# A change to a kernel

A Trainium2 kernel in Tile. Each change is traced through the code before it is run; then its result is given, and at the end why.

## The inputs

From the reference program:

~~~python
kernel_name = 'mk_recurrent_d4_jaxref_r8_ff26d2'
~~~

The reference program's inputs, by name, type and shape:

~~~text
L0_attn_x: float32 [2, 1024, 128]
L0_attn_Wq: float32 [128, 1024]
L0_attn_bq: float32 [1024]
L0_attn_Wk: float32 [128, 256]
L0_attn_bk: float32 [256]
L0_attn_Wv: float32 [128, 256]
L0_attn_bv: float32 [256]
L0_attn_Wo: float32 [1024, 128]
L0_attn_bo: float32 [128]
L0_ffn_Wr: float32 [128, 8]
L0_ffn_W1: float32 [8, 128, 512]
L0_ffn_b1: float32 [8, 512]
L0_ffn_W2: float32 [8, 512, 128]
L0_ffn_b2: float32 [8, 128]
L1_attn_W_K: float32 [16, 64, 128]
L1_attn_W_Q: float32 [16, 64, 128]
L1_attn_W_V: float32 [16, 64, 128]
L1_attn_W_O: float32 [128, 1024]
L1_ffn_Wr: float32 [128, 8]
L1_ffn_Wg: float32 [8, 128, 64]
L1_ffn_Wu: float32 [8, 128, 64]
L1_ffn_Wd: float32 [8, 64, 128]
L1_ffn_Sg: float32 [128, 128]
L1_ffn_Su: float32 [128, 128]
L1_ffn_Sd: float32 [128, 128]
L1_ffn_expert_bias: float32 [8]
L2_attn_w_qkv: float32 [128, 1536]
L2_attn_b_qkv: float32 [1536]
L2_attn_w_fc: float32 [512, 128]
L2_attn_b_fc: float32 [128]
L2_attn_gamma: float32 [128]
L2_attn_beta: float32 [128]
L2_ffn_w1_w: float32 [512, 128]
L2_ffn_w1_s: float32 [512]
L2_ffn_w2_w: float32 [512, 128]
L2_ffn_w2_s: float32 [512]
L2_ffn_h1_w: float32 [512, 512]
L2_ffn_h1_s: float32 [512]
L2_ffn_h2_w: float32 [512, 512]
L2_ffn_h2_s: float32 [512]
L2_ffn_w3_w: float32 [128, 512]
L2_ffn_w3_s: float32 [128]
L3_attn_Wq: float32 [128, 1024]
L3_attn_Wkv: float32 [128, 64]
L3_attn_null_kv: float32 [64]
L3_attn_Wout: float32 [1024, 128]
L3_ffn_Wr: float32 [128, 8]
L3_ffn_br: float32 [8]
L3_ffn_W1: float32 [8, 128, 512]
L3_ffn_b1: float32 [8, 512]
L3_ffn_W2: float32 [8, 512, 128]
L3_ffn_b2: float32 [8, 128]
~~~

## The kernel

This version passes the check below. Parts that the changes do not touch are left out, as marked.

~~~python
from contextlib import ExitStack
import concourse.bass as bass
import concourse.tile as tile
from concourse import mybir
from concourse._compat import with_exitstack
from concourse.masks import make_identity
F32 = mybir.dt.float32
F32R = mybir.dt.float32r
BF = mybir.dt.bfloat16
F16 = mybir.dt.float16
I32 = mybir.dt.int32
U32 = mybir.dt.uint32
AF = mybir.ActivationFunctionType
ALU = mybir.AluOpType
AX = mybir.AxisListType
# ... lines 16 to 18 left out
T = B * S
NT = T // 128
P = 128
BIG = 1.0e30
ORDER = ((0, 1, 2, 3), (4, 0, 5, 1, 6, 2, 7, 3))
def f(ap):
    return ap.bitcast(F32)
# ... lines 26 to 33 left out
class Arena:
# ... lines 35 to 45 left out
    def get(self, shape, dt=F32, at=None):
        n = 1
        for s in shape[1:]:
            n *= s
        words = n if dt in (F32, F32R, I32, U32) else (n + 1) // 2
        n = (words + 7) // 8 * 8
        slot = next(q for q in at or sorted(self.tiles)
                    if self.tiles[q][1] == (dt is F32R) and self.top[q] + n <= self.SLOTS[q])
        v = self.tiles[slot][0][:shape[0], self.top[slot]:self.top[slot] + words]
        self.top[slot] += n
        if dt is not F32:
            v = v.bitcast(dt)
        if len(shape) > 2:
            names = "abc"[:len(shape) - 1]
            v = v.rearrange(f"p ({' '.join(names)}) -> p {' '.join(names)}", **dict(zip(names[1:], shape[2:])))
        return v
    def pair(self, shape, at=None):
        return self.get(shape, F32R, at), self.get(shape, F32R, at)
class K:
    LAG = 1
    EARLY = 1.3
    def __init__(self, tc, ctx):
# ... lines 68 to 75 left out
        self.x, self.g = t("x", [P, NT, D]), t("g", [P, NT, D])
# ... lines 77 to 82 left out
        self.V = Ring([t(f"V{i}", [P, 8, P]) for i in range(3)])
# ... lines 84 to 92 left out
        self.ar = Arena(e("arena"))
# ... lines 94 to 105 left out
    def bank(self, n=512, p=P, kind="pj"):
        t = self.banks[kind].tile([P, 512], F32, name=kind, tag="bank")
        return t[:p, :n]
# ... lines 109 to 113 left out
    def consts(self):
        nc, const = self.nc, self.const
        self.ident = const.tile([P, P], F32, name="ident")
        make_identity(nc, self.ident)
        self.minus = const.tile([P, P], F32R, name="minus")
        nc.scalar.mul(self.minus, self.ident, -1.0)
        self.tri = const.tile([P, 512], BF, name="tri")
        nc.gpsimd.memset(self.tri, 0.0)
        nc.gpsimd.affine_select(out=self.tri[:, 384:512], in_=self.tri[:, 384:512], pattern=[[-1, P]],
                                compare_op=ALU.is_ge, fill=-BIG, base=0, channel_multiplier=1)
# ... lines 124 to 128 left out
        self.low = const.tile([P, 1], F32, name="low")
# ... lines 130 to 132 left out
        for par in range(2):
            for h in range(2):
                for o, v in ((0, -1.0), (4, 1.0)):
                    nc.gpsimd.affine_select(out=s[:, :, par, :], in_=s[:, :, par, :], pattern=[[-8, 4], [0, 64]],
                                            compare_op=ALU.not_equal, fill=v, base=-32 * par - 64 * h - o,
                                            channel_multiplier=1)
# ... lines 139 to 142 left out
        for o in range(4, 8):
            nc.gpsimd.affine_select(out=l[:, :, o], in_=l[:, :, o], pattern=[[-8, 16]],
                                    compare_op=ALU.not_equal, fill=1.0, base=-o, channel_multiplier=1)
        nc.vector.tensor_reduce(self.low, l, AX.XY, ALU.add)
# ... lines 147 to 150 left out
    def split_to(self, hi, lo, src, hi_eng="a", lo_eng="v"):
        nc = self.nc
        if hi_eng == "a":
            nc.scalar.copy(hi, src)
# ... lines 155 to 163 left out
    def spread(plan, thunks, n0, n1):
        total = sum(w for _, w in thunks) or 1
        done = 0.0
        for t, w in thunks:
            plan.setdefault(n0 + min(n1 - n0 - 1, int((done + w / 2) / total * (n1 - n0))), []).append((t, w))
            done += w
    @staticmethod
    def weave(main, *others):
        n = sum(s[1] for s in main) or 1
        st = [[0, 0.0, sum(s[1] for s in l) or 1] for l, _ in others]
# ... lines 174 to 183 left out
        for (l, _), q in zip(others, st):
# ... lines 185 to 188 left out
        st = self.sp.tile([P, 8, 6], F32, name="nst", bufs=1)
# ... lines 190 to 197 left out
    def layernorm(self, b, keep):
        nc, x, xT = self.nc, self.x, self.xT
        st = {}
        def half(c):
# ... lines 202 to 209 left out
            for i in range(4):
                nc.tensor.transpose(ps[:, i * P:(i + 1) * P], self.ln[:, i, :], self.ident)
            cols = slice(i0 * P, i0 * P + 512)
            self.split_to(xT[0][:, cols], xT[1][:, cols], ps)
        return [(lambda: half(0), 3), (lambda: half(1), 3)]
# ... lines 215 to 221 left out
    def q_pair(self, proj, low, rest):
        nc = self.nc
        QA = [self.QA.next() for _ in range(2)]
        QB = [self.QB.next() for _ in range(2)]
        def part(h):
            src = proj(h)
            A, B = QA[h], QB[h]
            nc.scalar.copy(A[0:64, 0, :], src[0:64])
            nc.scalar.copy(A[64:128, 1, :], src[64:128])
            if low:
                nc.scalar.copy(A[0:64, 1, :], src[64:128])
# ... lines 233 to 235 left out
            for p in range(2):
                r = slice(64 * p, 64 * p + 64)
                if rest == "t":
                    nc.tensor.matmul(src[r], self.minus[r, r], A[r, p, :], start=False, stop=True, skip_group_check=True)
                    nc.scalar.copy(B[0:64, p, :], src[r])
# ... lines 241 to 244 left out
    def k_one(self, KA, KB, proj):
        nc = self.nc
        def part(h):
            src = proj(h)
            cols = slice(h * 512, h * 512 + 512)
            nc.scalar.copy(KA[0:64, cols], src[0:64])
            nc.scalar.copy(KB[0:64, cols], src[0:64])
            nc.vector.tensor_tensor(KA[64:128, cols], src[0:64], f(KA[0:64, cols]), ALU.subtract)
        return [(lambda h=h: part(h), 1.8) for h in range(2)]
    def k_two(self, KA, KB, proj):
        nc = self.nc
        def part(h):
            src = proj(h)
            cols = slice(h * 512, h * 512 + 512)
            nc.scalar.copy(KA[0][0:64, cols], src[0:64])
            nc.scalar.copy(KA[1][64:128, cols], src[64:128])
# ... lines 261 to 265 left out
    def max_pass(self, QA, QB, KH, null=None):
        nc = self.nc
        M = self.sp.tile([P, 2, 8], F32, name="M")
        def one(i, par):
            k, r = KH[par]
            lhsT = QA[i // 4][r:r + 64, par, (i % 4) * P:(i % 4 + 1) * P]
            init = -BIG if null is None else null[0][:, par, i:i + 1]
            acc = M[:, par, i:i + 1]
            n = (i + 1) * P
            if n > 512:
# ... lines 276 to 278 left out
                nc.vector.tensor_reduce(m0, a, AX.X, ALU.max)
                if null is not None:
# ... lines 281 to 286 left out
            junk = self.sp.tile([P, 512], BF, name="junk", bufs=1)
            nc.vector.tensor_tensor_reduce(junk[:, :w], a, self.tri[:, 512 - w:512], 1.0, init,
                                           ALU.add, ALU.max, acc)
        st = {}
        def rows():
# ... lines 292 to 294 left out
            if null is not None:
# ... lines 296 to 300 left out
        def spread():
            t = self.bank(P, p=16)
            nc.tensor.transpose(t, f(st["r"]).rearrange("p r h i -> p (r h i)"), self.ident)
# ... lines 304 to 314 left out
        def weights():
            _, pn, sums, c = null
            t = self.bank(P, p=64)
            nc.tensor.transpose(t, st["N"], self.ident)
            NM = self.sp.tile([64, P], F32, name="NN", tag="NM")
            nc.vector.tensor_copy(NM, t)
            for par in range(2):
# ... lines 322 to 325 left out
                for half in range(2):
                    r0 = 64 * half + 32 * par + 8 * c
                    i0 = 8 * par + 4 * half
                    for r in (r0, r0 + 4):
                        nc.sync.dma_start(out=sums[r:r + 1, :].rearrange("o (i q) -> o i q", q=P), in_=NM[i0:i0 + 4])
        post = [] if null is None else [(parts, 1), (lambda: None, 1), (weights, 0.3)]
# ... lines 332 to 334 left out
    def attn_steps(self, c, pro, zT, SUM):
        nc = self.nc
        QA, QB, KA, KB, V, null = (pro[k] for k in ("QA", "QB", "KA", "KB", "V", "null"))
        shared = len(KA) == 1
        accs = [None, None]
        st = {}
        def scores(half, kc):
            o = max(0, P * kc - 512 * half)
            n = 512 - o
            kk = slice(kc * P, kc * P + P)
            p = st[half, kc] = self.pp.tile([P, 2, 512], F32, name="Pt")
            if shared and n <= 256:
                s = self.bank(2 * n, kind="sc").rearrange("p (h n) -> p h n", h=2)
                nc.tensor.matmul(s, KA[0][:, kk], QA[half][:, :, o:], start=True, stop=False)
                nc.tensor.matmul(s, KB[0][0:65, kk], QB[half][0:65, :, o:], start=False, stop=True)
                nc.scalar.activation(p[:, :, o:], s, AF.Exp, scale=0.125)
            else:
                for par in range(2):
                    s = self.bank(n, kind="sc")
                    nc.tensor.matmul(s, KA[par % len(KA)][:, kk], QA[half][:, par, o:], start=True, stop=False)
                    nc.tensor.matmul(s, KB[par % len(KB)][0:65, kk], QB[half][0:65, par, o:], start=False, stop=True)
                    nc.scalar.activation(p[:, par, o:], s, AF.Exp, scale=0.125)
            if kc >= 4 * half:
                nc.gpsimd.affine_select(out=p[:, :, o:o + P], in_=p[:, :, o:o + P], pattern=[[0, 2], [1, P]],
                                        compare_op=ALU.is_ge, fill=0.0, base=0, channel_multiplier=-1)
        def values(half, kc):
            order = ORDER[half]
            n = order.index(kc)
            if n == 0:
                st["z"] = self.acc.tile([P, 512], F32, name="z", tag="z")
                accs[half] = self.ap_.tile([P, 2, 512], F32, name="A")
            z, A, p = st["z"], accs[half], st[half, kc]
            o = max(0, P * kc - 512 * half)
            last = n == len(order) - 1
            for par in range(2):
                nc.tensor.matmul(z[64 * par:64 * par + 64, o:], V[par](kc), p[:, par, o:],
                                 start=(n == 0), stop=(last and null is None), skip_group_check=null is not None)
            if last and null is not None:
                nc.tensor.matmul(z, null[1], null[0][:, 512 * half:512 * half + 512],
                                 start=False, stop=True, skip_group_check=True)
            if last:
                nc.scalar.copy(zT[:, 512 * half:512 * half + 512], z)
            if n == 1:
                first = st[half, order[0]]
# ... lines 379 to 383 left out
        def sums():
            for half in range(2):
                for par in range(2):
                    r = 64 * half + 32 * par
                    nc.tensor.matmul(SUM[r:r + 32, :], self.E[:, 24 - 8 * c:56 - 8 * c], accs[half][:, par, :],
# ... lines 389 to 391 left out
        def step(n):
            if n < len(idx):
                scores(*idx[n])
            if n >= lag:
                values(*idx[n - lag])
# ... lines 397 to 399 left out
    def attn_finish(self, g, zT, SUM, Wo, bo, nsum):
        nc = self.nc
        st = {}
        def recip():
            R = self.pp.tile([P, 2, 512], F32, name="R", tag="Pt")
            if nsum is not None:
                nc.vector.tensor_tensor(R[:, 0, :], nsum, SUM, ALU.add)
            for q in range(4):
                cols = slice(q * P, q * P + P)
                nc.vector.reciprocal(R[:, 0, cols], (SUM if nsum is None else R[:, 0, :])[:, cols])
# ... lines 410 to 412 left out
            nc.vector.scalar_tensor_tensor(st["r"], R[:, 0, :], self.low, f(h), ALU.mult, ALU.subtract)
        def scale(half, c):
            rows = slice(64 * half, 64 * half + 64)
            cols = slice(512 * half, 512 * half + 512)
# ... lines 417 to 419 left out
        def proj(half, i):
            if i == 0:
                st["o"] = self.bank()
            for c in range(4):
                nc.tensor.matmul(st["o"][:, i * P:(i + 1) * P], zT[c][:, (4 * half + i) * P:(4 * half + i + 1) * P],
                                 Wo[:, c, :], start=(c == 0), stop=(c == 3))
            if i == 3:
                o = st["o"].rearrange("p (i d) -> p i d", d=P)
                s = self.s[:, 4 * half:4 * half + 4, :]
                if g == 1:
                    nc.vector.tensor_tensor(s, s, o, ALU.add)
                elif bo is not None:
                    nc.vector.tensor_tensor(s, o, bo.to_broadcast((P, 4, P)), ALU.add)
                else:
                    nc.scalar.copy(s, o)
        th = []
        for half in range(2):
            th += [(lambda h=half, c=c: scale(h, c), 0.4) for c in range(4)]
            th += [(lambda h=half, i=i: proj(h, i), 0.9) for i in range(4)]
        return [(recip, 2)], th
    def gate(self, b):
        nc = self.nc
        def half(h):
# ... lines 443 to 446 left out
        return [(lambda: half(0), 1), (lambda: half(1), 1)]
# ... lines 448 to 450 left out
    def prologue(self, n):
# ... lines 452 to 454 left out
        same = lambda i: i in self.jobs and self.jobs[i][0] is L
        if same(n + 1):
            prep = L.prep(*self.jobs[n + 1][1:])
            early = L.early(*self.jobs[n + 1][1:])
        if same(n + 2):
            load = [(lambda: L.load(*self.jobs[n + 2][1:]), 0)]
        return (p["k"] + p["m0"],
                p["q1"] + prep + p["m1"] + p["rows"] + (p["more"] or [(lambda: None, 1.5)]) + load + early + p["spread"])
    def job(self, n, side, after=([], [])):
# ... lines 464 to 470 left out
        self.zs.append(zT)
# ... lines 472 to 477 left out
    def logits(self, L, w, tiles, bias):
        nc, xT = self.nc, self.xT
        n = len(tiles)
        ps = self.bank(8 * n)
# ... lines 482 to 484 left out
        ps = ps.rearrange("p (n e) -> p n e", e=8)
        if bias is None:
            nc.vector.tensor_copy(L, ps)
        else:
            nc.vector.tensor_tensor(L, ps, bias.to_broadcast((P, n, 8)), ALU.add)
        return L
    def softmax8(self, p, L, m):
        nc = self.nc
        sh = tuple(L.shape)
        nc.vector.tensor_reduce(m[:, :, 0], L, AX.X, ALU.max)
        nc.vector.tensor_tensor(p, L, m.to_broadcast(sh), ALU.subtract)
        nc.scalar.activation(p, p, AF.Exp)
        nc.vector.tensor_reduce(m[:, :, 0], p, AX.X, ALU.add)
        nc.vector.reciprocal(m, m)
        nc.vector.tensor_tensor(p, p, m.to_broadcast(sh), ALU.mult)
    def top2(self, V, vals, hots, W, b):
        nc = self.nc
        sh = tuple(V.shape)
        for j in range(2):
            m, h = vals[j], hots[j]
            nc.vector.tensor_reduce(m[:, :, 0], V, AX.X, ALU.max)
            nc.vector.tensor_tensor(h, V, m.to_broadcast(sh), ALU.is_equal)
            nc.vector.tensor_tensor(h, h, self.prefer.to_broadcast(sh), ALU.mult)
            nc.vector.tensor_reduce(b[:, :, 0], h, AX.X, ALU.max)
            nc.vector.tensor_tensor(h, h, b.to_broadcast(sh), ALU.is_equal)
            if j == 0:
                nc.vector.scalar_tensor_tensor(W, h, -BIG, V, ALU.mult, ALU.add)
                V = W
        return vals, hots
class Layer0:
# ... lines 515 to 518 left out
    def begin(self):
        k, nc, ar = self.k, self.k.nc, self.k.ar
        Wq, bq, Wk, bk, Wv, bv, Wo, bo, rope = self.a
        self.cs = ar.get([P, 2, S], at="b")
        self.t, self.ts = (Ring([ar.get([P, 512], at="c") for _ in range(2)]) for _ in range(2))
# ... lines 524 to 533 left out
        nc.scalar.dma_start(out=self.bvb[:, 0, :], in_=row(bv).to_broadcast((P, 256)))
        nc.scalar.dma_start(out=self.bob[:, 0, :], in_=row(bo).to_broadcast((P, P)))
        self.bo = self.bob
    def load(self, b, c):
# ... lines 538 to 542 left out
        if kh is not None:
# ... lines 544 to 559 left out
    def prep(self, b, c):
        k = self.k
        r = self.raw.pop((b, c))
        th = []
        for n, ring in (("q", k.qw), ("k", k.kw), ("v", k.vw)):
            if n in r:
# ... lines 566 to 569 left out
                th.append((lambda n=n, w=w: k.split_to(*w, r[n], "a", "p"), 0.3))
# ... lines 571 to 578 left out
        st = {}
# ... lines 580 to 593 left out
        th, self.q = self.rotary(b, self.w["q"], self.bq[:, c:c + 1])
# ... lines 595 to 597 left out
    def prologue(self, b, c):
        k, nc = self.k, self.k.nc
        more = []
        if c % 4 == 0:
            V, wv = k.V.next(), self.w["v"]
            self.V = V
            def vproj(j):
# ... lines 605 to 609 left out
                nc.vector.tensor_tensor(V[:, 4 * j:4 * j + 4, :], ps.rearrange("p (i d) -> p i d", d=P),
                                        self.bvb[:, :, vc].to_broadcast((P, 4, P)), ALU.add)
            more = [(lambda j=j: vproj(j), 1.3) for j in range(2)]
# ... lines 613 to 616 left out
        if kh is not None:
# ... lines 618 to 621 left out
            if (b, c) == (0, 0):
                self.K = K
                q = [[k1[0], more[0], q[0], k2[0], self.q1, k1[1], more[1]], [q[1], k2[1]]]
                k2, more = [None] * 2, []
        if (b, c) != (0, 0):
            q = [[q[0]] + [t for t in k1[:1] if t], [q[1]] + [t for t in k1[1:] if t]]
        KA, KB = self.K
        m0, m1, rows, spread = k.max_pass(QA, QB, [(KA[0:64], 0)] * 2)
        V = self.V
        vs = [lambda kc: V[:, kc, 64 * (h % 2):64 * (h % 2) + 64] for p in range(2)]
        p = {"QA": QA, "QB": QB, "KA": [KA], "KB": [KB], "V": vs, "null": None, "k": q[0], "q1": q[1],
             "m0": m0, "m1": m1 + [t for t in k2 if t], "rows": rows, "spread": spread, "more": more}
        if kh is not None:
            self.K = K
        return p
class Layer1:
    bo = None
    def __init__(self, k, WK, WQ, WV, WO):
# ... lines 640 to 642 left out
        self.raw, self.w, self.V, self.wos = {}, {}, {}, {}
    def begin(self):
        k, ar = self.k, self.k.ar
        ar.renew("bc", True)
        ar.renew("e", False)
        self.KA = [ar.get([P, S], F32R) for _ in range(2)] + k.KA
        self.KB = [ar.get([P, S], F32R) for _ in range(2)] + k.KB
# ... lines 650 to 663 left out
    def prep(self, b, c):
# ... lines 665 to 668 left out
        def qk():
            ps = k.bank(256)
            nc.tensor.transpose(ps[:, 0:P], r["q"], k.ident)
            nc.tensor.transpose(ps[:, P:256], r["k"], k.ident)
            k.split_to(*wq, ps[:, 0:P])
            k.split_to(*wk, ps[:, P:256])
        th = [(qk, 0.6)]
        if "v" in r:
            wv = self.w["v"] = k.vw.next()
            def v():
                ps = k.bank(256)
                for j in range(2):
                    nc.tensor.transpose(ps[:, j * P:(j + 1) * P], r["v"][:, j, :], k.ident)
                k.split_to(*wv, ps)
            th.append((v, 0.6))
        if c % 4 == 0:
            w = self.wos[b, c // 4] = k.wo.next()
            def o():
                ps = k.bank()
                for i in range(4):
                    nc.tensor.transpose(ps[:, i * P:(i + 1) * P], self.won[:, i * P:(i + 1) * P], k.ident)
                nc.scalar.copy(w.rearrange("p c d -> p (c d)"), ps)
            th.append((o, 0.8))
# ... lines 692 to 698 left out
    def prologue(self, b, c):
        k, nc = self.k, self.k.nc
        more = []
        if c % 2 == 0:
            V2 = self.V[b, c], self.V[b, c + 1] = k.V.next(), k.V.next()
            wv = self.w["v"]
            def vproj(j):
# ... lines 706 to 710 left out
                for n in range(2):
                    nc.scalar.copy(V2[n][:, 2 * j:2 * j + 2, :], ps[:, :, n * P:(n + 1) * P])
            more = [(lambda j=j: vproj(j), 0.7) for j in range(4)]
        QA, QB, q = k.q_pair(k.proj(b, self.w["q"]), False, "v")
        s = 2 * (c % 2)
        KA, KB = self.KA[s:s + 2], self.KB[s:s + 2]
        kth = k.k_two(KA, KB, k.proj(b, self.w["k"]))
        m0, m1, rows, spread = k.max_pass(QA, QB, [(KA[0][0:64], 0), (KA[1][64:128], 64)])
        V = self.V[b, c]
        vs = [lambda kc, p=p: V[:, kc, 64 * p:64 * p + 64] for p in range(2)]
        return {"QA": QA, "QB": QB, "KA": KA, "KB": KB, "V": vs, "null": None, "k": [q[0]] + kth,
                "q1": [q[1]], "m0": m0, "m1": m1, "rows": rows, "spread": spread, "more": more}
class Layer3:
# ... lines 724 to 727 left out
    def begin(self):
        k, nc, ar = self.k, self.k.nc, self.k.ar
# ... lines 730 to 735 left out
        self.pn = Ring([ar.get([6, S], F32R, at="b") for _ in range(2)])
        self.nsums = Ring([ar.get([P, 512], at="c") for _ in range(2)])
# ... lines 738 to 743 left out
        nc.sync.dma_start(out=nb[:, 0, :], in_=null_kv.rearrange("(o d) -> o d", o=1).to_broadcast((P, 64)))
        for c in range(4):
# ... lines 746 to 748 left out
            nc.vector.tensor_tensor(t, t, nb.to_broadcast((P, 4, 64)), ALU.mult)
            nc.vector.tensor_reduce(raw[:, P + 4 * c:P + 4 * c + 4], t, AX.X, ALU.add)
# ... lines 751 to 776 left out
    def prologue(self, b, c):
        k, nc = self.k, self.k.nc
        kth = []
        if c == 0:
            self.K = KA, KB = k.KA[b], k.KB[b]
            kth = k.k_one(KA, KB, k.proj(b, tuple(t[:, 0:P] for t in self.wk)))
            V, sn = self.V, self.sn = k.V.next(), self.sn
            w = tuple(t[:, 64:144] for t in self.wk)
            def vproj(j):
# ... lines 786 to 789 left out
                nc.scalar.copy(V[:, 4 * j:4 * j + 4, 0:64], ps[:, :, 0:64])
# ... lines 791 to 795 left out
        KA, KB = self.K
        V, sn = self.V, self.sn
# ... lines 798 to 801 left out
        vs = [lambda kc: V[:, kc, 0:64] for p in range(2)]
        return {"QA": QA, "QB": QB, "KA": [KA], "KB": [KB], "V": vs, "null": (pn, self.nv), "k": [q[0]] + kth,
                "q1": [q[1]], "m0": m0, "m1": m1, "rows": rows, "spread": spread, "more": []}
class Ffn1:
    def __init__(self, k, Wr, Wg, Wu, Wd, Sg, Su, Sd, bias):
        self.k, self.a = k, (Wr, Wg, Wu, Wd, Sg, Su, Sd, bias)
    def begin(self):
        k, nc, ar = self.k, self.k.nc, self.k.ar
        Wr, Wg, Wu, Wd, Sg, Su, Sd, bias = self.a
        ar.renew("af", True)
        ar.renew("dg", False)
# ... lines 813 to 818 left out
        self.h = [ar.get([P, 512], at="de") for _ in range(5)]
        self.th = Ring([ar.get([P, 512], at="de") for _ in range(2)])
        ar.reset(m)
        raw = [ar.get([P, 5, P], at="d") for _ in range(2)]
        s, wr = ar.get([40, 4, 2, 64], at="d"), ar.get([P, 8], at="d")
        def loads():
# ... lines 825 to 829 left out
            nc.sync.dma_start(out=self.bias[:, 0, :], in_=bias.rearrange("(o d) -> o d", o=1).to_broadcast((P, 8)))
# ... lines 831 to 833 left out
            for par in range(2):
                for h in range(2):
                    nc.gpsimd.affine_select(out=s[:, :, par, :], in_=s[:, :, par, :], pattern=[[-2, 4], [0, 64]],
                                            compare_op=ALU.not_equal, fill=1.0, base=-par - 32 * h,
                                            channel_multiplier=1)
            nc.gpsimd.memset(f(self.rT), 0.0)
        def splits():
# ... lines 841 to 843 left out
            nc.scalar.copy(self.selE, s.rearrange("p c r m -> p c (r m)"))
        return [(loads, 1), (lambda: None, 3), (splits, 3)]
    def batch(self, b):
        k, nc = self.k, self.k.nc
        st = {}
        S8, S1 = [self.small[:, j] for j in range(4)], [self.tiny[:, j].rearrange("p (n o) -> p n o", o=1) for j in range(8)]
        xT, rT = k.xT, self.rT
        def route():
            L = k.logits(S8[0], self.wr, range(8 * b, 8 * b + 8), self.bias)
# ... lines 853 to 859 left out
            nc.vector.tensor_tensor(h1, h1, p1.to_broadcast((P, 8, 8)), ALU.mult)
            nc.vector.tensor_tensor(h2, h2, e.to_broadcast((P, 8, 8)), ALU.mult)
            nc.vector.tensor_tensor(h1, h1, h2, ALU.add)
            st["rw"] = h1
        def spread(c):
            t = k.bank(p=8)
            for i in range(4):
                nc.tensor.transpose(t[:, i * P:(i + 1) * P], st["rw"][:, 4 * c + i, :], k.ident)
            nc.scalar.copy(rT[0:8, :], t)
# ... lines 869 to 891 left out
        th = [(route, 2)]
# ... lines 893 to 895 left out
class Layer2:
    def __init__(self, k, attn, ffn):
        self.k, self.a, self.w = k, attn, ffn
    def first_weights(self):
        k, nc, ar = self.k, self.k.nc, self.k.ar
        w1_w, w1_s, w2_w, w2_s, h1_w, h1_s, h2_w, h2_s, w3_w, w3_s = self.w
        W = self.W = {}
# ... lines 903 to 906 left out
        self.stage = Ring([ar.get([P, 512], at="f") for _ in range(2)])
        self.ta, self.tt = (Ring([ar.get([P, 256], at="g") for _ in range(2)]) for _ in range(2))
        th = []
# ... lines 910 to 915 left out
        th.append((scales, 0))
# ... lines 917 to 919 left out
    def transposed(self, pair, src, dst):
        k, nc = self.k, self.k.nc
        st = {}
# ... lines 923 to 925 left out
        def turn():
            b = k.bank()
            for i in range(4):
                nc.tensor.transpose(b[:, i * P:(i + 1) * P], st["t"][:, i, :], k.ident)
# ... lines 930 to 932 left out
        th = []
# ... lines 934 to 937 left out
    def begin(self, pool):
# ... lines 939 to 942 left out
        W = self.W
# ... lines 944 to 947 left out
        W["b"], W["bfc"], W["fc"] = t("bqk", [1, 1024]), t("bfc", [1, P]), k.V.next()[0:64]
        W["vT"], W["bv"] = t("wvT", [P, 4, P]), t("bvT", [P, 4])
        W["ones"], W["onesr"] = t("ones1", [P, 1]), t("onesr", [1, P])
        self.gam, self.bet = t("gam", [P, 1, P]), t("bet", [P, 1, P])
        self.xn, self.o = k.V.next(), k.s
        self.G, self.srow, self.U, self.u = t("G", [P, P + 1]), t("srow", [1, P]), t("U", [P, 512]), t("u", [1, 512])
        self.am, self.A, self.AT = t("am", [P, 4, 1]), t("A", [P, 4, 64]), k.V.next()[0:64, 0:4, :].rearrange("p a b -> p (a b)")
# ... lines 955 to 957 left out
        def loads():
# ... lines 959 to 962 left out
            nc.scalar.dma_start(out=self.gam[:, 0, :], in_=row(gamma).to_broadcast((P, P)))
            nc.scalar.dma_start(out=self.bet[:, 0, :], in_=row(beta).to_broadcast((P, P)))
            nc.scalar.dma_start(out=W["bv"], in_=b_qkv[1024:1536].rearrange("(c p) -> p c", p=P))
            nc.gpsimd.memset(W["ones"], 1.0)
            nc.gpsimd.memset(W["onesr"], 1.0)
        def values():
            b = k.bank()
            for c in range(4):
                nc.tensor.transpose(b[:, c * P:(c + 1) * P], qkv[:, 1024 + c * P:1024 + (c + 1) * P], k.ident)
            nc.scalar.copy(W["vT"].rearrange("p c d -> p (c d)"), b)
        return [(loads, 0)], self.hidden("h2", h2_w, 4) + self.hidden("w3", w3_w, 1), [(values, 1)]
    def attn(self, b):
        k, nc, W = self.k, self.k.nc, self.W
        st = {}
# ... lines 977 to 982 left out
        def gram():
# ... lines 984 to 987 left out
            for i in range(8):
                mm(ps[:, P:P + 1], xn[:, i, :], W["ones"], start=(i == 0), stop=(i == 7))
            for i in range(8):
                mm(sr, W["ones"], xn[:, i, :], start=(i == 0), stop=(i == 7))
            nc.scalar.copy(self.G, ps)
            nc.scalar.copy(self.srow, sr)
        def keys():
# ... lines 995 to 999 left out
            nc.scalar.copy(self.U, ps)
            ps = k.bank(p=1)
            mm(ps, G[:, P:P + 1], W["k"], start=True, stop=True)
            nc.vector.scalar_tensor_tensor(self.u, bk, float(S), ps, ALU.mult, ALU.add)
        def scores():
# ... lines 1005 to 1013 left out
            nc.vector.tensor_reduce(m[:, :, 0], v, AX.X, ALU.max)
            nc.vector.tensor_tensor(A, v, m.to_broadcast(sh), ALU.subtract)
            nc.scalar.activation(A, A, AF.Exp, scale=0.125)
            nc.vector.tensor_reduce(m[:, :, 0], A, AX.X, ALU.add)
            nc.vector.reciprocal(m, m)
            nc.vector.tensor_tensor(A, A, m.to_broadcast(sh), ALU.mult)
        def fold():
            ps = k.bank(p=64)
            for c in range(4):
                nc.tensor.transpose(ps[:, c * P:(c + 1) * P], self.A[:, c, :], k.ident)
            AT = self.AT
            nc.scalar.copy(AT, ps)
# ... lines 1026 to 1029 left out
            nc.scalar.copy(self.U, ps)
        def fold2():
# ... lines 1032 to 1038 left out
            nc.scalar.copy(self.Wf, ps)
# ... lines 1040 to 1043 left out
            nc.scalar.copy(self.bb, ps)
# ... lines 1045 to 1057 left out
        def affine():
            nc.gpsimd.tensor_tensor(self.o, self.o, self.gam.to_broadcast((P, 8, P)), ALU.mult)
            nc.gpsimd.tensor_tensor(self.o, self.o, self.bet.to_broadcast((P, 8, P)), ALU.add)
# ... lines 1061 to 1068 left out
    def ffn(self, c):
# ... lines 1070 to 1072 left out
        st = {}
# ... lines 1074 to 1107 left out
        def turn():
            ps = k.bank(256, kind="sc")
            for i in range(2):
                nc.tensor.transpose(ps[:, i * P:(i + 1) * P], st["t"][:, i * P:(i + 1) * P], k.ident)
# ... lines 1112 to 1115 left out
class Moe:
# ... lines 1117 to 1120 left out
    def begin(self):
        k, nc, ar = self.k, self.k.nc, self.k.ar
# ... lines 1123 to 1125 left out
        self.rows, self.wt = ar.get([P, NT, 2], U32, at="g"), ar.get([P, NT, 2], at="g")
# ... lines 1127 to 1130 left out
        self.b2e = ar.get([P, P], at="dg")
        m = ar.mark()
        self.X, self.xt, self.Y = ar.get([P, nt, P], at="de"), ar.pair([P, w]), ar.get([P, nt, P], at="e")
        self.h = [ar.get([P, 2, w], at="de") for _ in range(2)]
        self.t = None if self.gelu else Ring([ar.get([P, w], at="c") for _ in range(2)])
        ends = [ar.mark()]
        ar.reset(m)
        route = self.route()
        ends.append(ar.mark())
        ar.reset(m)
        self.y = Ring([ar.get([P, P]) for _ in range(4)])
        self.cb = Ring([ar.get([P, 4, P]) for _ in range(2)])
        self.ct = ar.get([P, 512])
        ar.reset(*ends)
        pause = lambda w: (lambda: None, w)
        th = [(self.load_biases, 0), pause(3), (self.biases, 1)] + route
        th += [(lambda: self.weights(0), 0.5), (lambda: self.split(), 0.5), (lambda: self.gather(0), 1)]
        for u in range(8):
            th += [pause(2), (self.turn, 1)]
            if u < 7:
                th.append((lambda u=u: self.gather(u + 1), 1))
            th.append(pause(1))
            th += [(lambda u=u, c=c: self.up(u, c), 1 if self.gelu else 0.6) for c in (2, 3, 0, 1)]
            if self.gelu:
                th.append((self.act, 1))
            th.append(pause(2 if self.gelu else 1))
# ... lines 1157 to 1159 left out
        return th + [(lambda: None, 2)] + [(lambda i=i: self.combine(i), 1.5) for i in range(0, NT, 4)]
    def consts(self):
        nc, ar = self.k.nc, self.k.ar
        g = lambda shape, dt=F32: ar.get(shape, dt, at="g")
        C = self.C = {"iota": g([P, P], F16), "tok": g([P, NT]), "ones": g([P, P], BF), "tri": g([P, P], BF)}
        m = ar.mark()
        io, it = ar.get([P, P], I32), ar.get([P, NT], I32)
        ar.reset(m)
        nc.gpsimd.iota(io, pattern=[[1, P]], base=0, channel_multiplier=0)
        nc.vector.tensor_copy(C["iota"], io)
        nc.gpsimd.iota(it, pattern=[[P, NT]], base=0, channel_multiplier=1)
        nc.vector.tensor_copy(C["tok"], it)
        nc.vector.memset(C["ones"], 1.0)
        nc.gpsimd.affine_select(out=C["tri"], in_=C["ones"], pattern=[[1, P]], compare_op=ALU.is_ge, fill=0.0,
                                base=0, channel_multiplier=-1)
    def load_biases(self):
        self.k.nc.sync.dma_start(out=self.w1n[0:32, 0:P], in_=self.b1.rearrange("e (c p) -> (e c) p", p=P))
    def biases(self):
        k, nc = self.k, self.k.nc
        t = self.w1n[0:32, 0:P]
        ps = k.bank(32)
        nc.tensor.transpose(ps, t, k.ident[:32, :32])
# ... lines 1182 to 1184 left out
    def weights(self, e):
# ... lines 1186 to 1188 left out
        nc.sync.dma_start(out=self.b2e, in_=self.b2[e].rearrange("(o d) -> o d", o=1).to_broadcast((P, P)))
    def split(self):
        self.k.split_to(*self.w1, self.w1n)
    def gather(self, u):
        nc = self.k.nc
        for j in range(self.nt):
            ix = self.idx[:, self.nt * u + j:self.nt * u + j + 1]
            nc.gpsimd.indirect_dma_start(out=self.X[:, j, :], out_offset=None, in_=self.k.xd,
                                         in_offset=bass.IndirectOffsetOnAxis(ap=ix, axis=0))
    def turn(self):
        k, nc = self.k, self.k.nc
        for j0, m in ((0, 4), (4, 1)) if self.gelu else ((0, 3),):
            ps = k.bank(m * P)
            for j in range(m):
                nc.tensor.transpose(ps[:, j * P:(j + 1) * P], self.X[:, j0 + j, :], k.ident)
# ... lines 1204 to 1226 left out
        ps = k.bank(P)[:n]
# ... lines 1228 to 1237 left out
    def combine(self, i0):
        k, nc = self.k, self.k.nc
        acc = self.cb.next()
        for i in range(i0, i0 + 4):
            y = [self.y.next() for _ in range(2)]
# ... lines 1243 to 1249 left out
    def running_count(self, H, q, e):
        nc, C = self.k.nc, self.C
        t = self.k.bank(NT * q)
        nc.tensor.matmul(t, C["ones"], H.rearrange("p i q -> p (i q)"), start=True, stop=True)
        a = self.k.bank(NT * q)
        nc.tensor.matmul(a, C["tri"], H.rearrange("p i q -> p (i q)"), start=True, stop=True)
        t = t.rearrange("p (i q) -> p i q", q=q)
        nc.vector.memset(e[0][:, 0, :], 0.0)
        nc.vector.tensor_copy(e[0][:, 1:, :], t[:, :NT - 1, :])
        d, s = 1, 0
        while d < NT:
            nc.vector.tensor_copy(e[1 - s][:, :d, :], e[s][:, :d, :])
            nc.vector.tensor_tensor(e[1 - s][:, d:, :], e[s][:, d:, :], e[s][:, :NT - d, :], ALU.add)
# ... lines 1263 to 1265 left out
    def invert(self, slot):
        k, nc, C, ar = self.k, self.k.nc, self.C, self.k.ar
        n = 8 * self.nt
        si, lo = ar.get([P, NT, 2], I32), ar.get([P, NT, 2], I32)
        lf, hf = ar.get([P, NT, 2]), ar.get([P, NT, 2])
        Ls, Rs = Ring([ar.get([P, P], F16) for _ in range(4)]), Ring([ar.get([P, n], F16) for _ in range(4)])
        st = {}
        def digits():
            nc.vector.tensor_copy(si, slot)
            nc.vector.tensor_scalar(lo, si, 127, None, ALU.bitwise_and)
            nc.vector.tensor_scalar(si, si, 7, None, ALU.arith_shift_right)
            nc.vector.tensor_copy(lf, lo)
            nc.vector.tensor_copy(hf, si)
        def hot(i):
            st[i] = []
            for j in range(2):
                L, R = Ls.next(), Rs.next()
                nc.vector.tensor_scalar(L, C["iota"], lf[:, i, j:j + 1], None, ALU.is_equal)
                nc.vector.tensor_scalar(R, C["iota"][:, :n], hf[:, i, j:j + 1], C["tok"][:, i:i + 1],
                                        ALU.is_equal, ALU.mult)
                st[i].append((L, R))
        def step(i):
            if i < NT:
                hot(i)
            if i == 1:
                st["p"] = k.bank(n)
            if i:
                for j, (L, R) in enumerate(st.pop(i - 1)):
                    nc.tensor.matmul(st["p"], L, R, start=(i + j == 1), stop=(i == NT and j == 1))
        def out():
            nc.vector.tensor_copy(self.idx, st["p"])
        return [(digits, 1)] + [(lambda i=i: step(i), 0.6) for i in range(NT + 1)] + [(out, 0.5)]
    def pick(self, r, t, hots, V):
        nc = self.k.nc
        for j in range(2):
            nc.vector.tensor_tensor(t, hots[j], V[j] if isinstance(V, (list, tuple)) else V, ALU.mult)
            nc.vector.tensor_reduce(r[:, :, j], t, AX.X, ALU.add)
    def finish_route(self, slot, keep, s):
        nc = self.k.nc
        nc.vector.tensor_tensor(self.rows, slot, keep, ALU.mult)
        nc.vector.tensor_scalar(s, slot, -16383.0, None, ALU.add)
        nc.vector.tensor_tensor(s, s, keep, ALU.mult)
        nc.vector.tensor_scalar(s, s, 16383.0, None, ALU.add)
    def bases(self, ei, ef):
        nc = self.k.nc
        nc.gpsimd.iota(ei, pattern=[[self.nt * P, 8]], base=-1, channel_multiplier=0)
        nc.vector.tensor_copy(ef, ei)
        return ef.to_broadcast((P, NT, 8))
    def route(self):
        k, nc, ar = self.k, self.k.nc, self.k.ar
        G = lambda: ar.get([P, NT, 8])
        one = lambda: ar.get([P, NT, 1])
        two = lambda: ar.get([P, NT, 2])
        L, p, h, W, t = G(), G(), (G(), G()), G(), G()
        z, v, bb = one(), (one(), one()), one()
        H = ar.get([P, NT, 2, 8], BF)
        e = [ar.get([P, NT, 16]) for _ in range(2)]
        rank, keep, slot, sd = two(), two(), two(), two()
        wr, wrn = ar.pair([P, 8]), ar.get([P, 8])
        bias = None if self.br is None else ar.get([P, 1, 8])
        ei, ef = ar.get([P, 1, 8], I32), ar.get([P, 1, 8])
        st = {}
        def begin():
            nc.sync.dma_start(out=wrn, in_=self.Wr)
            if bias is not None:
                nc.sync.dma_start(out=bias[:, 0, :], in_=self.br.rearrange("(o d) -> o d", o=1).to_broadcast((P, 8)))
            k.split_to(*wr, wrn, "v")
        def scores():
            k.logits(L, wr, range(NT), bias)
            k.softmax8(p, L, z)
        def best():
            k.top2(p, v, h, W, bb)
        th = [(begin, 1), (lambda: None, 3), (scores, 2), (best, 3)]
        if self.gelu:
            def weights():
                nc.vector.tensor_tensor(z, v[0], v[1], ALU.add)
                nc.vector.reciprocal(z, z)
                for j in range(2):
                    nc.vector.tensor_tensor(self.wt[:, :, j:j + 1], v[j], z, ALU.mult)
                    nc.vector.tensor_copy(H[:, :, j, :], h[j])
            def count():
                cnt = self.running_count(H.rearrange("p i k e -> p i (k e)"), 16, e)
                cnt = cnt.rearrange("p i (k e) -> p i k e", k=2)
                self.pick(rank, t, h, [cnt[:, :, j, :] for j in range(2)])
                nc.vector.tensor_scalar(keep, rank, 320.5, None, ALU.is_lt)
                self.pick(slot, t, h, self.bases(ei, ef))
                nc.vector.tensor_tensor(slot, slot, rank, ALU.add)
                nc.vector.tensor_scalar(slot[:, :, 1], slot[:, :, 1], 320.0, None, ALU.add)
                nc.vector.tensor_tensor(self.wt, self.wt, keep, ALU.mult)
                self.finish_route(slot, keep, sd)
# ... lines 1356 to 1392 stand in the diff
            ps = k.bank(P)
            nc.tensor.matmul(ps, self.C["ones"], H[:, :, 0, :], start=True, stop=True)
            nc.vector.tensor_reduce(left[:, 0, :], ps.rearrange("p (i e) -> p e i", e=8), AX.X, ALU.add)
            nc.vector.tensor_scalar(left, left, -1.0, cap + 0.5, ALU.mult, ALU.add)
        def count():
            cnt = self.running_count(H.rearrange("p i k e -> p i (k e)"), 16, e)
            cnt = cnt.rearrange("p i (k e) -> p i k e", k=2)
            nc.vector.tensor_tensor(t, cnt[:, :, 1, :], left.to_broadcast((P, NT, 8)), ALU.is_lt)
            nc.vector.tensor_tensor(eq, eq, t, ALU.mult)
            nc.vector.tensor_tensor(gt, gt, eq, ALU.add)
            nc.vector.tensor_copy(H2, gt)
        def places():
            pos = self.running_count(H2, 8, [x[:, :, :8] for x in e])
            nc.vector.tensor_tensor(pos, pos, self.bases(ei, ef), ALU.add)
            self.pick(keep, t, h, gt)
            self.pick(slot, t, h, pos)
# ... lines 1409 to 1417 stand in the diff
    import numpy as np
    d = 64
    inv = (1.0 / np.float32(10000.0) ** (np.arange(0, d, 2, dtype=np.float32) / np.float32(d))).astype(np.float32)
    ang = inv[:, None] * np.arange(S, dtype=np.float32)[None, :]
    c, s = np.cos(ang).astype(np.float32), np.sin(ang).astype(np.float32)
    return np.stack([np.concatenate([c, c, c, c]), np.concatenate([-s, s, -s, s])])
@with_exitstack
def recurrent_kernel(ctx, tc, a, rope, out):
    nc = tc.nc
    k = K(tc, ctx)
    ar = k.ar
    names = lambda p, n: [a[f"{p}_{q}"] for q in n.split()]
    L0 = Layer0(k, *names("L0_attn", "Wq bq Wk bk Wv bv Wo bo"), rope)
    L1 = Layer1(k, *names("L1_attn", "W_K W_Q W_V W_O"))
    L2 = Layer2(k, names("L2_attn", "w_qkv b_qkv w_fc b_fc gamma beta"),
                names("L2_ffn", "w1_w w1_s w2_w w2_s h1_w h1_s h2_w h2_s w3_w w3_s"))
    L3 = Layer3(k, *names("L3_attn", "Wq Wkv null_kv Wout"))
    w = names("L0_ffn", "Wr W1 b1 W2 b2")
    F0 = Moe(k, True, w[0], None, *w[1:])
    F1 = Ffn1(k, *names("L1_ffn", "Wr Wg Wu Wd Sg Su Sd expert_bias"))
    F3 = Moe(k, False, *names("L3_ffn", "Wr br W1 b1 W2 b2"))
    k.start({16 * i + 8 * b + c: (L, b, c) for i, L in enumerate((L0, L1, L3)) for b in range(B) for c in range(8)})
    plan = {}
    run = lambda th: [s[0]() for s in th]
    put = lambda n, th: plan.setdefault(n, []).extend(th)
    def ready(n):
        L, b, c = k.jobs[n]
        L.load(b, c)
        th = L.prep(b, c) + L.early(b, c)
        L.load(b, c + 1)
        first, second = k.prologue(n)
        return th + first, second
    def jobs(n0, n1, after=lambda n: k.prologue(n + 1)):
        for n in range(n0, n1):
            if n == n1 - 1:
                k.job(n, plan.get(n, []), after(n))
            else:
                k.job(n, plan.get(n, []), k.prologue(n + 1))
    xin = a["L0_attn_x"].rearrange("b s d -> (b s) d")
    for h in range(4):
        nc.sync.dma_start(out=k.x[:, 4 * h:4 * h + 4, :], in_=tokens(xin[512 * h:512 * h + 512]))
    steps = k.open_steps()
    L0.begin()
    run(k.layernorm(0, True))
    first = F0.begin()
    k.weave(sum(ready(0), []), (k.layernorm(1, True) + first[:5], 1.0))
    k.spread(plan, first[5:], 0, 11)
    put(11, k.gate(0))
    put(12, k.layernorm(0, False))
    jobs(0, 15)
    L1.begin()
    put(15, F1.begin())
    k.spread(plan, F1.batch(0), 16, 22)
    put(17, k.gate(1) + k.layernorm(1, False))
    k.spread(plan, F1.batch(1), 22, 30)
    put(25, k.gate(0) + k.layernorm(0, True))
    jobs(15, 16, lambda n: ready(16))
    jobs(16, 31)
    put(31, L2.first_weights())
    jobs(31, 32, lambda n: ([], []))
    f = [L2.ffn(c) for c in range(8)]
    k.weave(f[0][0] + f[0][1] + f[1][0], (k.carry + k.fin + k.gate(1), 1.3))
    k.carry = k.fin = []
    steps.close()
    with k.tc.tile_pool(name="l2", bufs=1) as pool:
        loads, hidden, values = L2.begin(pool)
        run(loads)
        run(hidden)
        k.weave(f[0][2] + f[1][1] + f[0][3], (k.layernorm(1, True) + values, 1.3))
        for c in range(2, 9):
            if c % 4 == 2:
                b = c // 4
                first, last = L2.attn(b)
                n = len(first) // 2
            side = first[:n] if c % 4 == 2 else first[n:] if c % 4 == 3 else []
            more = []
            if c % 4 == 0:
                more = []
            main = (f[c][0] if c < 8 else []) + f[c - 1][2] + (f[c][1] if c < 8 else []) + f[c - 1][3]
            k.weave(main, (side, 1.2), (more, 1.2))
# ... lines 1498 to 1502 left out
    for th in ready(32):
        run(th)
    o = out.rearrange("b s d -> (b s) d")
    def store(b):
        def half(h):
            i = 8 * b + 4 * h
            nc.sync.dma_start(out=tokens(o[i * P:i * P + 512]), in_=k.x[:, i:i + 4, :])
        return [(lambda: half(0), 0), (lambda: half(1), 0)]
# ... lines 1511 to 1551 left out
~~~

## The check

Each version is built for the chip and then run in the instruction-level simulator with its race detector on. The run must end, and the outputs must be finite and agree with the reference within bounds. A version can fail by a data race, a semaphore race, a deadlock, NaN or inf, wrong values, a read of memory that it has not written, or a refusal by the build. The simulator fills memory that was never written with NaN and refuses most reads of bytes that still belong to an earlier tile. Tile gives a tile its slot at its first write; tiles of one tag take their slots in the order in which the code first writes them, while other ready work may be reordered; a deadlock over slots is found when the kernel is built.

## Change 1, to the kernel above

~~~diff
--- before.py
+++ after.py
@@ -1356,37 +1356,60 @@
             return th + [(weights, 1), (lambda: None, 1), (count, 5)] + self.invert(sd)
         cap = 308.0
         M, V, gt, eq = G(), G(), G(), G()
-        cur = [ar.get([P, 1, 8], I32) for _ in range(3)]
-        pw = ar.get([P, 30, 8], I32)
-        cmp, H2 = ar.get([P, NT, 8], BF), ar.get([P, NT, 8], BF)
-        n, ok, left = ar.get([P, 8]), ar.get([P, 1, 8], I32), ar.get([P, 1, 8])
+        VT, same, dg = ar.get([P, P]), ar.get([P, P], BF), ar.get([P, P], I32)
+        cand, low, more, ends, pw = (ar.get([P, n], I32) for n in (3, 1, 1, 16, 45))
+        pw = pw.rearrange("p (r j) -> p r j", j=3)
+        ok, tot, half, eye = ar.get([P, 3]), ar.get([P, 1]), ar.get([P, 2]), ar.get([P, 2, 8])
+        junk, cb, ones = ar.get([P, P], BF), ar.get([P, 4], BF)[:, 0:3], ar.get([P, P])
+        thr = ar.get([P, 1, 8], I32)
+        H2 = ar.get([P, NT, 8], BF)
+        left = ar.get([P, 1, 8])
         def values():
             nc.vector.tensor_tensor(M, h[0], h[1], ALU.add)
             nc.vector.tensor_tensor(V, p, M, ALU.mult)
             nc.vector.tensor_scalar(M, M, -1.0, None, ALU.add)
             nc.vector.tensor_tensor(V, V, M, ALU.add)
-            nc.vector.memset(cur[0], 0)
-            for b in range(30):
-                nc.gpsimd.memset(pw[:, b, :], 1 << b)
-            st["a"] = cur[0]
-        def bit(b):
-            a = st["a"]
-            cand = cur[1]
-            nc.vector.tensor_tensor(cand, a, pw[:, b:b + 1, :], ALU.add)
-            nc.vector.tensor_tensor(cmp, V, f(cand).to_broadcast((P, NT, 8)), ALU.is_ge)
-        def tried(b):
-            a = st["a"]
-            nxt = cur[2] if a is cur[0] else cur[0]
-            ps = k.bank(P)
-            nc.tensor.matmul(ps, self.C["ones"], cmp.rearrange("p i e -> p (i e)"), start=True, stop=True)
-            nc.vector.tensor_reduce(n, ps.rearrange("p (i e) -> p e i", e=8), AX.X, ALU.add)
-            nc.vector.tensor_scalar(ok[:, 0, :], n, cap - 0.5, float(1 << b), ALU.is_gt, ALU.mult)
-            nc.vector.tensor_tensor(nxt, a, ok, ALU.add)
-            st["a"] = nxt
+            nc.gpsimd.iota(dg, pattern=[[-1, P]], base=P, channel_multiplier=1)
+            nc.vector.tensor_scalar(dg, dg, 7, None, ALU.bitwise_and)
+            nc.vector.tensor_scalar(same, dg, 0.0, None, ALU.is_equal)
+            nc.gpsimd.memset(ones, 1.0)
+            nc.gpsimd.memset(low, 0)
+            for r in range(15):
+                for j in range(3):
+                    nc.gpsimd.memset(pw[:, r, j:j + 1], (j + 1) << (28 - 2 * r))
+        def turned():
+            ps = st["b"] = k.bank()
+            nc.tensor.transpose(ps[:, 0:P], V.rearrange("p i e -> p (i e)"), k.ident)
+            nc.scalar.copy(VT, ps[:, 0:P])
+        def tries(r):
+            nc.vector.tensor_tensor(cand, low.to_broadcast((P, 3)), pw[:, r, :], ALU.add)
+            for j in range(3):
+                nc.vector.tensor_scalar(junk, VT, f(cand[:, j:j + 1]), None, ALU.is_ge, ALU.add,
+                                        accum_out=cb[:, j:j + 1])
+        def digit(r):
+            ps = st["b"][:, P + 4 * r:P + 4 * r + 3]
+            nc.tensor.matmul(ps, same, cb, start=True, stop=True)
+            nc.vector.tensor_scalar(ok, ps, cap - 0.5, None, ALU.is_gt, ALU.add, accum_out=tot)
+            nc.vector.tensor_scalar(more, tot, float(1 << (28 - 2 * r)), None, ALU.mult)
+            nc.vector.tensor_tensor(low, low, more, ALU.add)
+            if r < 14:
+                tries(r + 1)
+        def threshold():
+            nc.vector.tensor_scalar(ends[:, 0:1], low, 0xffff, None, ALU.bitwise_and)
+            nc.vector.tensor_scalar(ends[:, 1:2], low, 16, None, ALU.arith_shift_right)
+            nc.vector.tensor_copy(half, ends[:, 0:2])
+            for j in range(2):
+                nc.vector.tensor_scalar(eye[:, j, :], k.ident[:, 0:8], half[:, j:j + 1], None, ALU.mult)
+        def shared():
+            ps = st["b"][:, 256:272]
+            nc.tensor.matmul(ps, ones, eye.rearrange("p j e -> p (j e)"), start=True, stop=True)
+            nc.vector.tensor_copy(ends[:, 0:8], ps[:, 0:8])
+            nc.vector.tensor_scalar(ends[:, 8:16], ps[:, 8:16], 65536.0, None, ALU.mult)
+            nc.vector.tensor_tensor(thr[:, 0, :], ends[:, 0:8], ends[:, 8:16], ALU.add)
         def parts():
-            thr = f(st["a"]).to_broadcast((P, NT, 8))
-            nc.vector.tensor_tensor(gt, V, thr, ALU.is_gt)
-            nc.vector.tensor_tensor(eq, V, thr, ALU.is_equal)
+            t8 = f(thr).to_broadcast((P, NT, 8))
+            nc.vector.tensor_tensor(gt, V, t8, ALU.is_gt)
+            nc.vector.tensor_tensor(eq, V, t8, ALU.is_equal)
             nc.vector.tensor_copy(H[:, :, 0, :], gt)
             nc.vector.tensor_copy(H[:, :, 1, :], eq)
         def places_left():
@@ -1409,9 +1432,10 @@
             for j in range(2):
                 nc.vector.tensor_tensor(self.wt[:, :, j:j + 1], v[j], keep[:, :, j:j + 1], ALU.mult)
             self.finish_route(slot, keep, sd)
-        th.append((values, 1))
-        for b in range(29, -1, -1):
-            th += [(lambda b=b: bit(b), 0.5), (lambda b=b: tried(b), 0.5)]
+        th += [(values, 1), (lambda: None, 1), (turned, 0.5), (lambda: tries(0), 1)]
+        for r in range(15):
+            th.append((lambda r=r: digit(r), 1.5))
+        th += [(threshold, 0.5), (lambda: None, 0.5), (shared, 0.5)]
         pause = (lambda: None, 1)
         return (th + [(parts, 1), pause, (places_left, 1), (count, 3), pause, (places, 4)] + self.invert(sd))
 def rope_table():
~~~

### Trace

1. The diff, in order.
 - Allocations in `Moe.route` (non-gelu branch): `cur`, the old `pw` [P,30,8], `cmp`, `n` and the old `ok` go. New are `VT`, `same`, `dg`, `cand`, `low`, `more`, `ends`, `pw` [P,15,3], `ok` [P,3], `tot`, `half`, `eye`, `junk`, `cb`, `ones` and `thr`. All come from the arena.
 - `values`: adds an iota, a mask chain, `ones`, `low=0` and 45 memsets of `pw`.
 - `turned`: one `k.bank()` in `st["b"]`, with columns 0:128 holding V transposed.
 - `tries` and `digit`: three counts per round; a matmul into columns 128+4r to 128+4r+2; update of `low`.
 - `threshold` and `shared`: the result is split into 16-bit halves, spread by a matmul into columns 256:272, and joined in `thr`.
 - `parts`: reads `thr`. The thunk list has 15 rounds instead of 30 pairs.

2. Arena growth. Words are rounded up to 8. Old: 3×8+240+64+64+8+8+8 = 416. New: 128 (`VT`) + 64 (`same`) + 128 (`dg`) + 8+8+8+16+48 (`cand` to `pw`) + 8+8+8+16 (`ok` to `eye`) + 64+8+128 (`junk`, `cb`, `ones`) + 8+64+8 = 728. Growth is 312 words, 1248 bytes. `get` takes the first slot with room. `SLOTS` and some of the `ar.renew` lines are left out, so the total cannot be formed. A small risk of refusal stays.

3. Shapes. `cand` rounds its allocation to 8 words but the view uses 3. `pw` is 45 wide, and `rearrange("p (r j) -> p r j", j=3)` gives 15×3. `cb` asks for 4 bf16 elements, 2 words, and is sliced to 3, matching the three-column output. The `n` in the generator is local to it, and no remaining closure reads the removed `n`.

4. Who writes each new name first? `same`, `ones`, `low` and `pw` are written in `values`. `VT` is written in `turned`, `cand` and all three `cb` columns in `tries(0)`. `ok`, `tot` and `more` are written in `digit` before use. `ends[:,0:2]` is written before `half`; `ends[:,0:8]` and `8:16` before `thr`. Both `eye` halves are written by the j loop. Nothing is read unwritten.

5. Does `same` pick equal experts? Transposing `"p i e -> p (i e)"` puts q = 8i+e on partitions, with 16×8 = 128 rows. `iota` gives 128 - j + q, from 1 to 255, so `bitwise_and` 7 is zero exactly when q ≡ j mod 8. The matmul output at q' therefore sums the 16 rows of expert q' mod 8. A row count is at most 128, exact in bf16; the fp32 sum is at most 2048. The counts equal the old `ones`-based ones, and every row of an expert holds the same count.

6. Radix search, first trip: r=0, shift 28, candidates 0x10000000, 0x20000000 and 0x30000000. Middle trip: r=7, shift 14, candidates low + 1, 2 and 3 times 16384. Last trip: r=14, shift 0. `ok` sums to 0..3, and counts fall monotonically with the candidate, so `tot` is the digit. The maximum is 0x3FFFFFFF, below the NaN patterns. Unchosen entries of V are -1 and never pass `is_ge`. If fewer than 308 are chosen, low stays 0 and `gt` takes the positives.

7. Can the int32 add damage the low digits? The Trainium skill (VectorE specifications) states fp32 internals, with integers exact only below 2^24. For low in 2^29..2^30 the spacing is 64. At r=11 (shift 6) all sums are exact. If the adds went through fp32, at r=12 (shift 4) low+16 would round to low, low+48 to low+64, and low+32 would be a tie. `cand` and the later `low + more` add the same numbers: `more` = tot×16 is exactly the chosen `pw` entry. So low lands on the candidate that passed the test. At r=13 and 14 the sum would then be low again. The threshold would then be at most a few dozen ulps below the 308th value, and the removed binary search would round in the same places. A difference would need two scores within about 64 ulps, and the old loop would have the same exposure. With exact adds the result is exact.

8. Spreading. `threshold` masks with 0xffff and shifts by 16, so the halves are below 65536 and 16384. `k.ident[:,0:8]` scaled by `half` keeps only partitions 0..7, where q=e. All-ones fp32 weights then give every partition half[e]. Each sum has a single nonzero term. Multiplying by 65536 is exact and below 2^30. The last add reproduces `low`. `f(thr)` is [P,1,8], broadcast over NT as before.

9. PSUM written bits. The transpose and 16 matmuls share a bank, and every `start=True` clears the bank's bits. Each is a closed one-matmul group (`start=True, stop=True`), so no partial sum is open to be overwritten. The PSUM page says bits are cleared but data stays. Columns: 0:128, then 128+4r to at most 187, then 256:272. They are disjoint and inside 512.

10. Bank collision or race? TensorE writes one column set while VectorE or ScalarE may read another in the same bank. All go through one tile, and accesses of two engines to one bank within a tensor are serialized. The chain orders them as well: the matmul reads `cb`, `ok` reads its output, and the next `tries` reads `low`. The same-engine pairs, such as accumulator `tot` then `more`, get tracked waits.

11. Does holding `st["b"]` over about 19 thunks deadlock? One slot of tag "bank" stays taken from `turned` to `shared`. The old loop took a bank per `tried`. `invert` keeps `st["p"]` over 17 thunks with side work, and `shared` is the last access before `places_left` and `running_count` take theirs. So `st["b"]` never overlaps `st["p"]`. No access to the held bank depends on a later bank. The buffer count is left out; one held bank needs no more than `invert` needs.

12. Operand legality. `f(cand[:, j:j+1])` is an fp32 per-partition scalar, as `lf[:, i, j:j+1]` is. Bitwise operations have int32 input and output. GpSimd touches only SBUF. `same` and `cb` are both bf16; `ones` and `eye` are both fp32. `ok` takes its single tensor input from PSUM, which is allowed.

13. `accum_out=cb[:, j:j+1]` is a bf16 destination for a sum, with `scalar2=None` and op1 `ALU.add` as the reduction. Does the builder refuse a low-precision accumulator? ScalarE and VectorE compute in fp32, so the value rounds only on the write, and 0..128 is exact. The Trainium skill does not say that such an output is illegal; it refuses int32 accumulator reads only, and this one is not int32. Whether the builder's low-precision check covers this form, or is lifted in the left-out lines, is not shown. This stays the main open risk.

14. Removed code: `cur`, `st["a"]`, `cmp` and the old `bit`/`tried` have no remaining user. `left`, `H2`, `gt` and `eq` keep their names and shapes, so `places_left` and `count` read them unchanged.

15. Weighing. Values, ordering, initialization and PSUM use close. The riskiest new access is the accumulator into `cb`, closed numerically by counts of at most 128, though its build legality is unproven. Arena room for 1248 more bytes comes second. The forecast is that the version should pass, with a build refusal the most likely alternative.

Verdict before the run: it passes the check (chance of passing: 76 in 100).

### Result

The version passed the check.

## Why change 1 passed

A near version was refused by the build:

~~~text
AssertionError: matmul output free dimension mismatch: expected 4 (rhs free dimension), but got 3
  line 473, in job: self.weave(steps, (back, self.EARLY), (side, 1.0))
  line 181, in weave: l[q[0]][0]()
  line 1437, in <lambda>: th.append((lambda r=r: digit(r), 1.5))
  line 1391, in digit: nc.tensor.matmul(ps, same, cb, start=True, stop=True)
~~~

From that version to this one:

~~~diff
--- before.py
+++ after.py
@@ -1361,5 +1361,5 @@
         pw = pw.rearrange("p (r j) -> p r j", j=3)
         ok, tot, half, eye = ar.get([P, 3]), ar.get([P, 1]), ar.get([P, 2]), ar.get([P, 2, 8])
-        junk, cb, ones = ar.get([P, P], BF), ar.get([P, 3], BF), ar.get([P, P])
+        junk, cb, ones = ar.get([P, P], BF), ar.get([P, 4], BF)[:, 0:3], ar.get([P, P])
         thr = ar.get([P, 1, 8], I32)
         H2 = ar.get([P, NT, 8], BF)
~~~

The place where this change could most easily break is the width of `cb`, the moving operand of `nc.tensor.matmul(ps, same, cb, start=True, stop=True)`. `Arena.get` sizes 2-byte tiles in 4-byte words: `words = n if dt in (F32, F32R, I32, U32) else (n + 1) // 2`. For a 2-D shape it returns `v.bitcast(dt)` with no cut back to the requested count. A request for `[P, 3]` in BF therefore takes (3+1)//2 = 2 words and comes back 4 elements wide.

The near version used that view directly. `digit` paired it with `ps = st["b"][:, P + 4 * r:P + 4 * r + 3]`, 3 columns, and the build stopped with "expected 4 (rhs free dimension), but got 3". The passing version asks for 4 elements and slices `[:, 0:3]`, so the operand and output are both 3 wide and `accum_out=cb[:, j:j+1]` fills exactly the columns read.

The other BF tiles allocated in the diff have even counts (`same` and `junk` 128; `H2`, kept from before, 16×8 = 128), and 4-byte tiles such as `cand` and `ok` keep their exact width.

The deciding rule, that the output width of a matmul without DoubleRow (as here) must equal its rhs width, comes from the message. The rounding comes from the code.

The trace in hindsight. Step 3 decided the width: "`cb` asks for 4 bf16 elements, 2 words, and is sliced to 3, matching the three-column output." It checked this version's match without stating that a request for 3 would have come back 4 wide, and the weighing ranked other risks higher. The recount of step 2 holds: 416 old words, 728 new, 312 more, 1248 bytes. The pass settles the doubts that rested on left-out lines: arena room in step 2, the bank count in step 11 and the build's acceptance of the bf16 `accum_out` in step 13. It does not settle how the chip does the int32 adds of step 7; that is not run on a chip.

To carry over. When a change requests a 2-byte tile with an odd element count from a word-based allocator, work out the width of the view returned and compare it with the matmul output it must match.
